# A change to a kernel

A Trainium2 kernel in Tile for eight cores. Each change is traced through the code before it is run; then its result is given, and at the end why.

## The inputs

From the reference program:

~~~python
kernel_name = 'mk_xattn_ffn_d1_seqx_r4_626ebd'
~~~

The reference program's inputs, by name, type and shape, before any split over the cores:

~~~text
x: bfloat16 [2, 512, 512]
ctx_512: bfloat16 [2, 1024, 128]
L0_xattn_Wq: bfloat16 [2048, 512]
L0_xattn_w_kc_q: bfloat16 [16, 128, 384]
L0_xattn_w_kc_kv: bfloat16 [16, 128, 128]
L0_xattn_W_qr: bfloat16 [16, 384, 64]
L0_xattn_W_kr: bfloat16 [16, 128, 64]
L0_xattn_Wo: bfloat16 [512, 2048]
L0_ffn_gate_w: bfloat16 [2048, 512]
L0_ffn_gate_b: bfloat16 [2048]
L0_ffn_val_w: bfloat16 [2048, 512]
L0_ffn_val_b: bfloat16 [2048]
L0_ffn_out_w: bfloat16 [512, 2048]
L0_ffn_out_b: bfloat16 [512]
~~~

## The kernel

This version passes the check below.

~~~python
import ml_dtypes
import numpy as np
import concourse.bass as bass
import concourse.tile as tile
from concourse import mybir
from concourse.libnrt import PhysicalAddress, logical_to_physical_core_id
from concourse.kernels.custom_comms.operand import get_peer_info
BF = mybir.dt.bfloat16
F8 = mybir.dt.float8e4
F32 = mybir.dt.float32
OP = mybir.AluOpType
AF = mybir.ActivationFunctionType
AX = mybir.AxisListType
ET = mybir.EngineType
HS = ("core_b", "hbm")
ALL = ("core_a", "core_b", "hbm")
ZLO = 1e-20
ZHI = 1e30
GE = (ET.PE, ET.DVE, ET.Activation, ET.Pool, ET.SP)
MAGIC = 12582912.0
GROUP = [list(range(8))]
def input_shard_spec():
    return {
        "x": ("core_a", None, None),
        "ctx_512": ("core_a", None, None),
        "L0_xattn_Wq": (HS, None),
        "L0_xattn_w_kc_q": (HS, None, None),
        "L0_xattn_w_kc_kv": (HS, None, None),
        "L0_xattn_W_qr": (HS, None, None),
        "L0_xattn_W_kr": (HS, None, None),
        "L0_xattn_Wo": (None, HS),
        "L0_ffn_gate_w": (ALL, None),
        "L0_ffn_val_w": (ALL, None),
        "L0_ffn_out_w": (None, ALL),
    }
def _q_tables():
    inv = (1.0 / 10000.0 ** (np.arange(0, 384, 2, dtype=np.float32) / np.float32(384))).astype(np.float32)
    f = np.arange(512, dtype=np.float32)[:, None] * inv[None, :]
    sin = np.repeat(np.sin(f), 2, axis=-1).T
    cos = np.repeat(np.cos(f), 2, axis=-1).T
    sp = np.concatenate([sin[192:], -sin[:192]], axis=0)
    t = np.stack([cos.reshape(3, 128, 512), sp.reshape(3, 128, 512)])
    return np.ascontiguousarray(t.transpose(2, 1, 0, 3)).astype(ml_dtypes.bfloat16)
def _kv_tables():
    inv = (1.0 / 10000.0 ** (np.arange(0, 128, 2, dtype=np.float32) / np.float32(128))).astype(np.float32)
    f = np.arange(1024, dtype=np.float32)[:, None] * inv[None, :]
    sin = np.repeat(np.sin(f), 2, axis=-1)
    cos = np.repeat(np.cos(f), 2, axis=-1)
    sg = np.concatenate([-sin[:, :64], sin[:, 64:]], axis=1)
    t = np.stack([cos, sg]).reshape(2, 128, 8, 128)
    return np.ascontiguousarray(t.transpose(1, 0, 2, 3)).astype(ml_dtypes.bfloat16)
def _route(arm, r):
    lg = arm.logical - arm.logical % 8 + r
    pa = PhysicalAddress.from_phys(logical_to_physical_core_id(lg, arm.node_id_4), node_id=arm.node_id_4)
    return get_peer_info(arm.pa, pa)
def _some_engines(mask, n, start):
    bits = [i for i in range(16) if mask >> i & 1]
    return sum(1 << bits[(start + k) % len(bits)] for k in range(n))
def kernel(tc: tile.TileContext, ins: dict, outs: list) -> None:
    nc = tc.nc
    V, A, T, G, SP = nc.vector, nc.scalar, nc.tensor, nc.gpsimd, nc.sync
    out = outs[0]
    qtab_d = nc.inline_tensor(_q_tables(), name="qtab")
    kvtab_d = nc.inline_tensor(_kv_tables(), name="kvtab")
    ident_d = nc.inline_tensor(np.eye(128).astype(ml_dtypes.bfloat16), name="identc")
    with (
        tc.tile_pool(name="w", bufs=1) as W,
        tc.tile_pool(name="work", bufs=2) as K,
        tc.tile_pool(name="ptp", bufs=4) as PTP,
        tc.tile_pool(name="ps_s", bufs=3, space=bass.MemoryType.PSUM) as PS,
        tc.tile_pool(name="ps_a", bufs=1, space=bass.MemoryType.PSUM) as PA,
        tc.tile_pool(name="ps_c", bufs=3, space=bass.MemoryType.PSUM) as PC,
        tc.manual_schedule(engines={ET.PE, ET.DVE, ET.Activation, ET.SP, ET.Pool}),
    ):
        xt = W.tile([128, 4, 512], BF, name="xt", tag="e6")
        xr = ins["x"][0, :, :].rearrange("(t p) d -> p t d", p=128)
        ident = W.tile([128, 128], BF, name="ident")
        wq = W.tile([128, 4, 512], BF, name="wq", tag="e7")
        wqs = ins["L0_xattn_Wq"][:, :].rearrange("(h p) d -> p h d", p=128)
        wqr = W.tile([128, 4, 3, 64], BF, name="wqr")
        wkr = W.tile([128, 4, 64], BF, name="wkr")
        wkcq = W.tile([128, 4, 384], BF, name="wkcq")
        wkcqs = ins["L0_xattn_w_kc_q"][:, :, :].rearrange("h k q -> k h q")
        ctx = W.tile([128, 8, 128], BF, name="ctx")
        kvtab = W.tile([128, 2, 8, 128], BF, name="kvtab_s", tag="e8")
        qtab = W.tile([128, 3, 2, 512], BF, name="qtab_s", tag="e1")
        SP.dma_start(out=xt[:, 0, :], in_=xr[:, 0, :])
        A.dma_start(out=xt[:, 1, :], in_=xr[:, 1, :])
        SP.dma_start(out=wq[:, 0, :], in_=wqs[:, 0, :])
        A.dma_start(out=ident[:], in_=ident_d[:])
        SP.dma_start(out=xt[:, 2, :], in_=xr[:, 2, :])
        A.dma_start(out=xt[:, 3, :], in_=xr[:, 3, :])
        SP.dma_start(out=ctx[:], in_=ins["ctx_512"][0, :, :].rearrange("(p b) d -> p b d", p=128))
        SP.dma_start(out=wqr[:], in_=ins["L0_xattn_W_qr"][:, :, :].rearrange("h (p c) r -> p h c r", c=3))
        SP.dma_start(out=wkr[:], in_=ins["L0_xattn_W_kr"][:, :, :].rearrange("h d r -> d h r"))
        SP.dma_start(out=kvtab[:], in_=kvtab_d[:])
        SP.dma_start(out=wkcq[:, 0, :], in_=wkcqs[:, 0, :])
        for c in range(3):
            SP.dma_start(out=qtab[:, c, :, :], in_=qtab_d[:, c, :, :])
        SP.dma_start(out=wq[:, 1:4, :], in_=wqs[:, 1:4, :])
        SP.dma_start(out=wkcq[:, 1:4, :], in_=wkcqs[:, 1:4, :])
        wgv = W.tile([128, 2, 2, 512], BF, name="wgv", tag="e2")
        for i, n in enumerate(("L0_ffn_gate_w", "L0_ffn_val_w")):
            SP.dma_start(out=wgv[:, i, :, :], in_=ins[n][:, :].rearrange("(j p) d -> p j d", p=128))
        wout = W.tile([128, 4, 256], BF, name="wout")
        SP.dma_start(out=wout[:], in_=ins["L0_ffn_out_w"][:, :].rearrange("(o p) h -> p o h", p=128))
        wkv = W.tile([128, 4, 128], BF, name="wkv")
        SP.dma_start(out=wkv[:], in_=ins["L0_xattn_w_kc_kv"][:, :, :].rearrange("h k d -> k h d"))
        wo = W.tile([128, 4, 512], BF, name="wo")
        SP.dma_start(out=wo[:], in_=ins["L0_xattn_Wo"][:, :].rearrange("(o p) h -> p o h", p=128))
        pid = SP.partition_id()
        grp = SP.snap(pid % 4)
        xown = W.tile([128, 512], BF, name="xown")
        SP.dma_start(out=xown[:], in_=ins["x"][0, bass.ds(grp * 128, 128), :])
        gbr = W.tile([2, 2048], BF, name="gbr")
        vb = W.tile([128, 2048], BF, name="vb")
        ob = W.tile([128, 512], BF, name="ob")
        SP.dma_start(out=ob[:], in_=ins["L0_ffn_out_b"][:].unsqueeze(0).partition_broadcast(128))
        SP.dma_start(out=gbr[:], in_=ins["L0_ffn_gate_b"][:].unsqueeze(0).partition_broadcast(2))
        SP.dma_start(out=vb[:], in_=ins["L0_ffn_val_b"][:].unsqueeze(0).partition_broadcast(128))
        negh = W.tile([128, 4], F32, name="negh")
        V.memset(negh[:], -0.5)
        onesf = W.tile([128, 128], F32, name="onesf")
        V.memset(onesf[:], 1.0)
        c128 = W.tile([128, 1], F32, name="c128")
        V.memset(c128[:], 128.0)
        wz = W.tile([128, 512], BF, name="wz")
        V.memset(wz[:], 0.0)
        kvr = W.tile([128, 8, 136], BF, name="kvr")
        G.memset(kvr[:, :, 128:129], 1.0)
        dum = W.tile([128, 1], F32, name="dum")
        A.activation(out=dum[:], in_=negh[:, 0:1], func=AF.Exp)
        def psc(dt=F32):
            return PC.tile([128, 512] if dt == F32 else [128, 1024], dt, tag="c", name="psc")
        def warm(n, m=512, pool=None):
            if pool is None:
                wp = PA.tile([128, 512], F32, tag="av", name="wp")
            else:
                wp = PS.tile([128, 512], F32, tag="sc", name="wp")
            for _ in range(n):
                T.matmul(wp[:, 0:m], lhsT=wz[:, 0:128], rhs=wz[:, 0:m], start=True, stop=True)
        def a4(ap, a=4):
            return ap.rearrange("p (a b) -> p a b", a=a)
        def ecopy(eng, dst, srct):
            if eng is A:
                A.copy(out=dst, in_=srct)
            else:
                V.tensor_copy(out=dst, in_=srct)
        wqc = W.tile([128, 4, 512], BF, name="wqc", tag="e5")
        wqm = W.tile([128, 4], F32, name="wqm")
        wqT = W.tile([128, 4, 512], BF, name="wqT")
        wqrT = W.tile([128, 2, 448], BF, name="wqrT")
        wkrT = W.tile([128, 2, 128], BF, name="wkrT")
        wfold = W.tile([128, 4, 6, 128], BF, name="wfold")
        woT = W.tile([128, 4, 512], BF, name="woT")
        vo = W.tile([128, 4, 512], BF, name="vo")
        starts = [0, 128, 256, 192, 320, 64]
        def wq_tr(h, eng=None):
            pt = psc(BF)
            for d in range(4):
                T.transpose(pt[:, d * 128 : (d + 1) * 128], wqc[:, h, d * 128 : (d + 1) * 128], ident[:])
            if eng is V:
                V.tensor_copy(out=wqT[:, :, h * 128 : (h + 1) * 128], in_=a4(pt[:, 0:512]))
            else:
                A.copy(out=wqT[:, :, h * 128 : (h + 1) * 128], in_=a4(pt[:, 0:512]))
        def rope_tr(p, eng):
            pt = psc(BF)
            for c in range(3):
                for j in range(2):
                    T.transpose(
                        pt[64 * j : 64 * j + 64, c * 128 : (c + 1) * 128], wqr[:, 2 * p + j, c, :], ident[:]
                    )
            T.transpose(
                pt[:, 384:512], wkr[:, 2 * p : 2 * p + 2, :].rearrange("p h r -> p (h r)"), ident[:]
            )
            ecopy(eng, wqrT[:, p, 0:384].rearrange("p (a c) -> p c a", c=3), a4(pt[:, 0:384], 3))
            ecopy(eng, wkrT[:, p, :], pt[:, 384:512])
            ecopy(eng, wqrT[:, p, 384:448], wqrT[:, p, 0:64])
        def fold(h, eng):
            lo = 64 * (h % 2)
            for part in range(2):
                pf = psc()
                for c in range(3):
                    s0 = starts[part * 3 + c]
                    T.matmul(
                        pf[:, c * 128 : (c + 1) * 128],
                        lhsT=wqrT[lo : lo + 64, h // 2, s0 : s0 + 128],
                        rhs=wkrT[lo : lo + 64, h // 2, :], start=True, stop=True,
                    )
                dst = wfold[:, h, part * 3 : part * 3 + 3, :]
                if eng is A:
                    A.copy(out=dst, in_=a4(pf[:, 0:384], 3))
                else:
                    V.tensor_copy(out=dst, in_=a4(pf[:, 0:384], 3))
        def vo_tr(h, eng):
            pt = psc(BF)
            for o in range(4):
                T.transpose(pt[:, o * 128 : (o + 1) * 128], wo[:, o, h * 128 : (h + 1) * 128], ident[:])
            ecopy(eng, woT[:, h, :], pt[:, 0:512])
        def vo_mm(h, eng):
            pf = psc()
            T.matmul(pf[:], lhsT=wkv[:, h, :], rhs=woT[:, h, :], start=True, stop=True)
            ecopy(eng, vo[:, h, :], pf[:])
        lnT = W.tile([128, 4, 512], BF, name="lnT", tag="f1")
        qpT = W.tile([128, 4, 512], BF, name="qpT")
        st_q = {}
        def qhk(h):
            pq = psc()
            for d in range(4):
                T.matmul(
                    pq[:], lhsT=wqT[:, d, h * 128 : (h + 1) * 128], rhs=lnT[:, d, :], start=d == 0, stop=d == 3
                )
            qT = K.tile([128, 512], BF, name="qT")
            A.copy(out=qT[:], in_=pq[:])
            st_q["qT"] = qT
            st_q["u"] = K.tile([128, 3, 2, 512], BF, name="u")
        def qbig(h, c):
            pb = psc()
            T.matmul(pb[:], lhsT=wkcq[:, h, c * 128 : (c + 1) * 128], rhs=st_q["qT"][:], start=True, stop=True)
            qb = K.tile([128, 512], BF, name="qb")
            A.copy(out=qb[:], in_=pb[:])
            for k in range(2):
                V.tensor_tensor(out=st_q["u"][:, c, k, :], in0=qb[:], in1=qtab[:, c, k, :], op=OP.mult)
        def qrot(h, cs):
            if 0 in cs:
                st_q["pq2"] = psc()
            pq2 = st_q["pq2"]
            for c in cs:
                for k in range(2):
                    T.matmul(
                        pq2[:], lhsT=wfold[:, h, k * 3 + c, :], rhs=st_q["u"][:, c, k, :],
                        start=k + c == 0, stop=k + c == 3,
                    )
            if 2 in cs:
                V.tensor_tensor(out=qpT[:, h, :], in0=pq2[:], in1=rbc[:], op=OP.mult)
        mv = W.tile([128, 4, 2], F32, name="mv")
        ve = W.tile([128, 4], F32, name="ve")
        rstd = W.tile([128, 4], F32, name="rstd")
        rbc = W.tile([128, 512], F32, name="rbc")
        identf = W.tile([128, 128], F32, name="identf")
        def ln_stats(t):
            st = K.tile([128, 6], F32, name="st")
            V.bn_stats(out=st[:], in_=xt[:, t, :])
            V.bn_aggr(out=mv[:, t, :], in_=st[:])
        def ln_rstd():
            V.tensor_scalar(out=ve[:], in0=mv[:, :, 1], scalar1=1e-5, scalar2=None, op0=OP.add)
            G.tensor_tensor(out=rstd[:], in0=ve[:], in1=negh[:], op=OP.pow)
        def ln_bcast():
            pr = psc()
            for t in range(4):
                T.matmul(
                    pr[:, t * 128 : (t + 1) * 128], lhsT=rstd[:, t : t + 1].broadcast_to([128, 128]), rhs=identf[:],
                    start=True, stop=True,
                )
            A.copy(out=rbc[:], in_=pr[:])
        def x_tr(t):
            pt = psc(BF)
            for d in range(4):
                T.transpose(pt[:, d * 128 : (d + 1) * 128], xt[:, t, d * 128 : (d + 1) * 128], ident[:])
            A.copy(out=lnT[:, :, t * 128 : (t + 1) * 128], in_=a4(pt[:, 0:512]))
        pq0 = PS.tile([128, 512], F32, tag="sc", name="pq0")
        def qhk0(t):
            for d in range(4):
                T.matmul(
                    pq0[:, t * 128 : (t + 1) * 128], lhsT=wqT[:, d, 0:128], rhs=lnT[:, d, t * 128 : (t + 1) * 128],
                    start=d == 0, stop=d == 3,
                )
        ln_stats(0)
        ln_stats(1)
        stw = K.tile([128, 6], F32, name="st")
        mvw = W.tile([128, 2], F32, name="mvw")
        V.bn_stats(out=stw[:], in_=wq[:, 0, :])
        V.bn_aggr(out=mvw[:], in_=stw[:])
        V.tensor_scalar(out=wqc[:, 0, :], in0=wq[:, 0, :], scalar1=mvw[:, 0:1], scalar2=None, op0=OP.subtract)
        V.tensor_copy(out=identf[:], in_=ident[:])
        ln_stats(2)
        ln_stats(3)
        ln_rstd()
        kt = W.tile([128, 8, 128], BF, name="kt")
        kc = W.tile([128, 8, 128], BF, name="kc")
        G.tensor_tensor(out=kt[:, :, 0:64], in0=ctx[:, :, 64:128], in1=kvtab[:, 1, :, 0:64], op=OP.mult)
        fall = [W.tile([128, 8, 256], BF, name="fall%d" % f) for f in range(2)]
        G.memset(fall[0][:], 0.0)
        warm(6)
        x_tr(0)
        x_tr(1)
        warm(1)
        x_tr(2)
        wq_tr(0)
        x_tr(3)
        warm(1)
        for t in range(4):
            qhk0(t)
        st_q["qT"] = K.tile([128, 512], BF, name="qT")
        st_q["u"] = K.tile([128, 3, 2, 512], BF, name="u")
        A.copy(out=st_q["qT"][:], in_=pq0[:])
        rope_tr(0, A)
        warm(1)
        V.tensor_tensor(out=kt[:, :, 64:128], in0=ctx[:, :, 0:64], in1=kvtab[:, 1, :, 64:128], op=OP.mult)
        V.tensor_tensor(out=kc[:], in0=ctx[:], in1=kvtab[:, 0, :, :], op=OP.mult)
        qbig(0, 0)
        V.tensor_tensor(out=kvr[:, :, 0:128], in0=kc[:], in1=kt[:], op=OP.add)
        kvrT = W.tile([128, 1024], BF, name="kvrT")
        qbig(0, 1)
        fold(0, A)
        qbig(0, 2)
        ln_bcast()
        pk = psc(BF)
        for b in range(8):
            T.transpose(pk[:, b * 128 : (b + 1) * 128], kvr[:, b, 0:128], ident[:])
        A.copy(out=kvrT[:, 0:512], in_=pk[:, 0:512])
        qrot(0, (0, 1, 2))
        A.copy(out=kvrT[:, 512:1024], in_=pk[:, 512:1024])
        rope_tr(1, A)
        def wq_center(h):
            junk = K.tile([128, 1024], BF, name="junk", tag="ka")
            A.activation(out=junk[:, 0:512], in_=wq[:, h, :], func=AF.Identity, accum_out=wqm[:, h : h + 1])
            eng = V if h == 1 else G
            eng.tensor_scalar(
                out=wqm[:, h : h + 1], in0=wqm[:, h : h + 1], scalar1=1.0 / 512, scalar2=None, op0=OP.mult
            )
            eng.tensor_scalar(
                out=wqc[:, h, :], in0=wq[:, h, :], scalar1=wqm[:, h : h + 1], scalar2=None, op0=OP.subtract
            )
        wq_center(1)
        G.memset(fall[1][:], 0.0)
        wsrc = (wgv[:, 0, :, :], wgv[:, 1, :, :], wout[:, :, :])
        asum = W.tile([128, 3], F32, name="asum")
        hp = W.tile([128, 3], F32, name="hp")
        hn = W.tile([128, 3], F32, name="hn")
        gsc = W.tile([128, 3], F32, name="gsc")
        wgvT = W.tile([128, 2, 4, 256], BF, name="wgvT")
        woutT = W.tile([128, 2, 512], BF, name="woutT")
        wgvA = [W.tile([128, 8, 4, 256], BF, name="wgvA%d" % i) for i in range(2)]
        woutA = W.tile([128, 8, 2, 512], BF, name="woutA")
        def gam_sum(i, eng):
            if eng is A:
                junk = K.tile([128, 1024], BF, name="junk", tag="ka")
                A.activation(
                    out=junk[:], in_=wsrc[i].rearrange("p a b -> p (a b)"), func=AF.Abs,
                    accum_out=asum[:, i : i + 1],
                )
                return
            V.tensor_reduce(
                out=asum[:, i : i + 1], in_=wsrc[i].rearrange("p a b -> p (a b)"), axis=AX.X, op=OP.add,
                apply_absolute_value=True,
            )
        gall = W.tile([16, 8, 3], F32, name="gall")
        def gam_send():
            pg = psc()
            T.matmul(pg[0:16, 0:3], lhsT=onesf[:, 0:16], rhs=asum[:], start=True, stop=True)
            gs = W.tile([16, 3], F32, name="gs")
            V.tensor_copy(out=gs[:], in_=pg[0:16, 0:3])
            with tc.collective(replica_groups=GROUP, shared_outs=[gall[:]], sems=1) as cc:
                inc = cc.remote_dma_broadcast_einops(
                    gall[:], gs[:], remote_sem=cc.sems[0], repeat="R p f -> S p R f"
                )
                cc.wait_inc(cc.sems[0], inc, acquire=[gall[:]])
        def gam_get():
            pg2 = psc()
            T.matmul(
                pg2[:, 0:24], lhsT=onesf[0:16, :], rhs=gall[:].rearrange("p a b -> p (a b)"), start=True, stop=True
            )
            gam = W.tile([128, 3], F32, name="gam")
            V.tensor_reduce(out=gam[:], in_=pg2[:, 0:24].rearrange("p (r f) -> p f r", f=3), axis=AX.X, op=OP.add)
            V.tensor_scalar(
                out=gam[:], in0=gam[:], scalar1=1.0 / (16 * 2048 * 512), scalar2=1e-5, op0=OP.mult, op1=OP.max
            )
            V.tensor_scalar(out=hp[:], in0=gam[:], scalar1=0.5, scalar2=None, op0=OP.mult)
            V.tensor_scalar(out=hn[:], in0=gam[:], scalar1=-0.5, scalar2=None, op0=OP.mult)
            V.tensor_scalar(out=gsc[:], in0=gam[:], scalar1=1.0 / 127.0, scalar2=None, op0=OP.mult)
        st_w = {}
        def tern_q(i):
            sf = wsrc[i].rearrange("p a b -> p (a b)")
            lo = K.tile([128, 1024], BF, name="tlo", tag="ka")
            hi = K.tile([128, 1024], BF, name="thi", tag="kc")
            qw = K.tile([128, 1024], BF, name="qw", tag="kb")
            V.tensor_scalar(out=lo[:], in0=sf, scalar1=hn[:, i : i + 1], scalar2=None, op0=OP.is_lt)
            V.tensor_scalar(out=hi[:], in0=sf, scalar1=hp[:, i : i + 1], scalar2=None, op0=OP.is_gt)
            V.tensor_tensor(out=qw[:], in0=hi[:], in1=lo[:], op=OP.subtract)
            st_w[i] = qw
        def tern_t(i):
            qw = st_w[i]
            pt = psc(BF)
            if i < 2:
                for d in range(4):
                    for j in range(2):
                        T.transpose(
                            pt[:, d * 256 + j * 128 : d * 256 + (j + 1) * 128],
                            qw[:, j * 512 + d * 128 : j * 512 + (d + 1) * 128], ident[:],
                        )
                V.tensor_copy(out=wgvT[:, i, :, :].rearrange("p a b -> p (a b)"), in_=pt[:])
            else:
                for j in range(2):
                    for o in range(4):
                        T.transpose(
                            pt[:, j * 512 + o * 128 : j * 512 + (o + 1) * 128],
                            qw[:, o * 256 + j * 128 : o * 256 + (j + 1) * 128], ident[:],
                        )
                V.tensor_copy(out=woutT[:].rearrange("p a b -> p (a b)"), in_=pt[:])
        def gather(dst, srct):
            with tc.collective(replica_groups=GROUP, shared_outs=[dst], sems=1) as cc:
                inc = cc.remote_dma_broadcast_einops(dst, srct, remote_sem=cc.sems[0], repeat="R p f -> S p R f")
                cc.wait_inc(cc.sems[0], inc, acquire=[dst])
        def gather_w(i):
            gather(
                wgvA[i][:].rearrange("p r b c -> p r (b c)"), wgvT[:, i, :, :].rearrange("p b c -> p (b c)")
            )
        def gather_o():
            gather(woutA[:].rearrange("p r a b -> p r (a b)"), woutT[:].rearrange("p a b -> p (a b)"))
        ctxA = W.tile([128, 4, 3, 128], BF, name="ctxA")
        ctxB = W.tile([128, 512], BF, name="ctxB")
        zA = W.tile([128, 3, 4], F32, name="zA")
        zB = W.tile([128, 4], F32, name="zB")
        st_a = {}
        def S(h, lb):
            sc = PS.tile([128, 512], F32, tag="sc", name="sc")
            T.matmul(sc[:], lhsT=kvrT[:, lb * 128 : (lb + 1) * 128], rhs=qpT[:, h, :], start=True, stop=True)
            pe = PTP.tile([128, 512], BF, name="pe")
            A.activation(out=pe[:], in_=sc[:], func=AF.Exp)
            st_a[lb] = pe
        def AV(h, lb):
            if lb == 0:
                st_a["av"] = PA.tile([128, 4, 256], F32, tag="av", name="av")
            av = st_a["av"]
            for sb in range(4):
                T.matmul(
                    av[:, sb, 0:129], lhsT=st_a[lb][:, sb * 128 : (sb + 1) * 128], rhs=kvr[:, lb, 0:129],
                    start=lb == 0 and sb % 2 == 0, stop=lb == 7 and sb % 2 == 1,
                )
        def norm(h):
            av = st_a["av"]
            rz = K.tile([128, 4], F32, name="rz")
            V.reciprocal(out=rz[:], in_=av[:, :, 128])
            cn = K.tile([128, 4, 128], BF, name="cn")
            for f in range(2) if h == 3 else [slice(0, 4)]:
                fs = slice(2 * f, 2 * f + 2) if h == 3 else f
                n = 2 if h == 3 else 4
                V.tensor_tensor(
                    out=cn[:, fs, :], in0=av[:, fs, 0:128],
                    in1=rz[:, fs].unsqueeze(2).broadcast_to([128, n, 128]), op=OP.mult,
                )
            V.tensor_copy(out=zA[:, h, :] if h < 3 else zB[:], in_=av[:, :, 128])
            st_a["cn"] = cn
        def cn_tr(h):
            pt = psc(BF)
            for sb in range(4):
                T.transpose(pt[:, sb * 128 : (sb + 1) * 128], st_a["cn"][:, sb, :], ident[:])
            V.tensor_copy(out=ctxA[:, :, h, :], in_=a4(pt[:, 0:512]))
        def run(fs):
            for f in fs:
                f[0](*f[1:])
        rcA = W.tile([128, 4, 3, 128], BF, name="rcA")
        rcB = W.tile([128, 4, 128], BF, name="rcB")
        voA = []
        st_c = {}
        def open_group():
            voA.extend(W.tile([128, 4, 512], BF, name="voA%d" % g, tag=t) for g, t in enumerate(("e6", "e7", "e5", "e8")))
            st_c["cm"] = tc.collective(
                replica_groups=GROUP, shared_outs=[rcA[:], rcB[:]] + [v[:] for v in voA], sems=3, stream="p"
            )
            st_c["cc"] = st_c["cm"].__enter__()
        def group_send(i, srcf, dstf):
            cc = st_c["cc"]
            for arm in tc.SwitchCoreId([ET.Pool], n=128):
                r = arm.logical % 8
                base = r - r % 4
                trs = []
                for j in range(4):
                    pi = _route(arm, base + j)
                    trs.append(
                        bass.RemoteDMATransfer(
                            dma_engine_mask=_some_engines(pi.peer_dma_mask, 4, 4 * j),
                            srcs=[srcf(j)],
                            dsts=[bass.Dst(dstf(r % 4), rid=pi.peer_routing_id, pnc=pi.peer_pid,
                                           write_sem=cc.sems[i].sem)],
                        )
                    )
                cc.remote_dma_fused(trs)
        def vo_send():
            open_group()
            group_send(
                0, lambda j: vo[:].rearrange("p a b -> p (a b)"), lambda g: voA[g][:].rearrange("p a b -> p (a b)")
            )
        zst = {}
        def guard(z, n, tag):
            c1 = W.tile([128, n], F32, name="zc1" + tag)
            c2 = W.tile([128, n], F32, name="zc2" + tag)
            zcn = W.tile([128, 1], F32, name="zcn" + tag)
            V.tensor_scalar(out=c1[:], in0=z, scalar1=ZLO, scalar2=None, op0=OP.is_ge)
            V.scalar_tensor_tensor(
                out=c2[:], in0=z, scalar=ZHI, in1=c1[:], op0=OP.is_le, op1=OP.mult, accum_out=zcn[:]
            )
            zst[tag] = zcn
        def flag(tag):
            pz = PC.tile([128, 512], F32, tag="c", name="pz")
            T.matmul(pz[0:1, 0:1], lhsT=zst[tag][:], rhs=onesf[:, 0:1], start=True, stop=True)
            zi = W.tile([1, 1], mybir.dt.int32, name="zi" + tag)
            V.tensor_copy(out=zi[:], in_=pz[0:1, 0:1])
            zst[tag] = zi
        def fallback(off, qs, dst):
            m2 = K.tile([128, 2], F32, name="m2")
            nm = K.tile([128, 1], F32, name="nm")
            for f in range(2):
                sc = PC.tile([128, 512], F32, tag="c", name="scf")
                T.matmul(sc[:], lhsT=qs, rhs=kvrT[:, 512 * f : 512 * f + 512], start=True, stop=True)
                V.tensor_reduce(out=m2[:, f : f + 1], in_=sc[:], axis=AX.X, op=OP.max)
            V.tensor_reduce(out=nm[:], in_=m2[:], axis=AX.X, op=OP.max)
            V.tensor_scalar(out=nm[:], in0=nm[:], scalar1=-1.0, scalar2=None, op0=OP.mult)
            pf = K.tile([128, 1024], BF, name="pf", tag="ka")
            for f in range(2):
                sc = PC.tile([128, 512], F32, tag="c", name="scf")
                T.matmul(sc[:], lhsT=qs, rhs=kvrT[:, 512 * f : 512 * f + 512], start=True, stop=True)
                A.activation(out=pf[:, 512 * f : 512 * f + 512], in_=sc[:], func=AF.Exp, bias=nm[:])
            pT = psc(BF)
            for lb in range(8):
                T.transpose(pT[:, lb * 128 : (lb + 1) * 128], pf[:, lb * 128 : (lb + 1) * 128], ident[:])
            pfT = K.tile([128, 1024], BF, name="pfT", tag="kb")
            V.tensor_copy(out=pfT[:], in_=pT[:])
            avf = psc()
            for lb in range(8):
                T.matmul(
                    avf[:, 0:129], lhsT=pfT[:, lb * 128 : (lb + 1) * 128], rhs=kvr[:, lb, 0:129],
                    start=lb == 0, stop=lb == 7,
                )
            rzf = K.tile([128, 1], F32, name="rzf")
            V.reciprocal(out=rzf[:], in_=avf[:, 128:129])
            cnf = K.tile([128, 128], BF, name="cnf")
            V.tensor_scalar(out=cnf[:], in0=avf[:, 0:128], scalar1=rzf[:], scalar2=None, op0=OP.mult)
            pc = psc(BF)
            T.transpose(pc[:, 0:128], cnf[:], ident[:])
            V.tensor_copy(out=dst, in_=pc[:, 0:128])
        def redo(tag, full, hs):
            good = nc.values_load(zst[tag][0:1, 0:1], engines=GE, min_val=0, max_val=full)
            with tc.If(good < full):
                with tc.For_i(0, 4, 1) as it:
                    off = it * 128
                    for h in hs:
                        if h == 3:
                            dst = ctxB[:, bass.ds(off, 128)]
                        else:
                            dst = ctxA[:].rearrange("p a b c -> p (a b c)")[:, bass.ds(it * 384 + h * 128, 128)]
                        fallback(off, qpT[:, h, bass.ds(off, 128)], dst)
        def guard_a():
            guard(zA[:].rearrange("p a b -> p (a b)"), 12, "a")
        def send_a():
            redo("a", 1536, (0, 1, 2))
            group_send(
                1, lambda j: ctxA[:, j, :, :].rearrange("p a b -> p (a b)"),
                lambda g: rcA[:, g, :, :].rearrange("p a b -> p (a b)"),
            )
        fills = {
            0: {2: [(wq_tr, 1, V), (wq_center, 2), (gam_sum, 0, V), (gam_sum, 1, V)],
                4: [(fold, 1, V), (gam_sum, 2, A)], 9: [(wq_tr, 2), (gam_send,), (vo_tr, 0, V)]},
            1: {2: [(fold, 2, V), (wq_center, 3)], 4: [(gam_get,), (tern_q, 0)], 8: [(tern_t, 0), (gather_w, 0)],
                9: [(wq_tr, 3), (vo_mm, 0, A)]},
            2: {2: [(fold, 3, V), (vo_tr, 1, V)], 3: [(vo_mm, 1, V)], 4: [(vo_tr, 2, A)], 5: [(vo_mm, 2, V)],
                8: [(vo_tr, 3, A)], 9: [(vo_mm, 3, V), (vo_send,)]},
            3: {2: [(tern_q, 1)], 4: [(tern_t, 1)], 3: [(tern_q, 2), (guard_a,)], 5: [(flag, "a")], 6: [(tern_t, 2)], 8: [(send_a,)]},
        }
        for h in range(4):
            def fill(k):
                run(fills[h].get(k, []))
            more = h < 3
            for lb in range(3):
                S(h, lb)
            if h > 0:
                cn_tr(h - 1)
            if 0 < h < 3:
                qhk(h + 1)
            fill(2)
            AV(h, 0)
            S(h, 3)
            fill(3)
            AV(h, 1)
            if h == 0:
                qhk(h + 1)
            S(h, 4)
            fill(4)
            if more:
                qbig(h + 1, 0)
            AV(h, 2)
            S(h, 5)
            fill(5)
            if more:
                qbig(h + 1, 1)
            AV(h, 3)
            S(h, 6)
            fill(6)
            if more:
                qbig(h + 1, 2)
            AV(h, 4)
            S(h, 7)
            if more:
                qrot(h + 1, (0, 1))
            AV(h, 5)
            if more:
                qrot(h + 1, (2,))
            fill(8)
            AV(h, 6)
            fill(9)
            AV(h, 7)
            norm(h)
        guard(zB[:], 4, "b")
        for f in range(2):
            warm(2 - f, pool=PS)
            pt = PS.tile([128, 1024], BF, tag="sc", name="pt3")
            for k in range(2):
                T.transpose(pt[:, k * 128 : (k + 1) * 128], st_a["cn"][:, 2 * f + k, :], ident[:])
            ecopy((A, V)[f], ctxB[:, 256 * f : 256 * f + 256], pt[:, 0:256])
        flag("b")
        redo("b", 512, (3,))
        group_send(2, lambda j: ctxB[:, j * 128 : (j + 1) * 128], lambda g: rcB[:, g, :])
        st_c["cc"].wait_inc(st_c["cc"].sems[0], 16, acquire=[v[:] for v in voA])
        st_c["cc"].wait_inc(st_c["cc"].sems[1], 16, acquire=[rcA[:]])
        st_c["cc"].wait_inc(st_c["cc"].sems[2], 16, acquire=[rcB[:]])
        st_c["cm"].__exit__(None, None, None)
        gather_w(1)
        gather_o()
        A.activation(out=dum[:], in_=negh[:, 0:1], func=AF.Silu)
        xs = psc()
        T.matmul(xs[:], lhsT=ident[:], rhs=xown[:], start=True, stop=False)
        for g in range(4):
            for h in range(3):
                T.matmul(xs[:], lhsT=rcA[:, g, h, :], rhs=voA[g][:, h, :], start=False, stop=False)
        for g in range(4):
            T.matmul(xs[:], lhsT=rcB[:, g, :], rhs=voA[g][:, 3, :], start=False, stop=g == 3)
        st2 = W.tile([128, 6], F32, name="st2")
        mv2 = W.tile([128, 2], F32, name="mv2")
        V.bn_stats(out=st2[:], in_=xs[:])
        V.bn_aggr(out=mv2[:], in_=st2[:])
        ve2 = W.tile([128, 1], F32, name="ve2")
        rs2 = W.tile([128, 1], F32, name="rs2")
        rl2 = W.tile([128, 1], F32, name="rl2")
        r127 = W.tile([128, 1], F32, name="r127")
        V.tensor_scalar(out=ve2[:], in0=mv2[:, 1:2], scalar1=1e-5, scalar2=None, op0=OP.add)
        G.tensor_tensor(out=rs2[:], in0=ve2[:], in1=negh[:, 0:1], op=OP.pow)
        G.tensor_scalar(out=rl2[:], in0=rs2[:], scalar1=127.0 * 1e5, scalar2=None, op0=OP.mult)
        xc = W.tile([128, 512], F32, name="xc", tag="e5")
        V.tensor_scalar(out=xc[:], in0=xs[:], scalar1=mv2[:, 0:1], scalar2=None, op0=OP.subtract)
        mx = W.tile([128, 1], F32, name="mx")
        V.tensor_reduce(out=mx[:], in_=xc[:], axis=AX.X, op=OP.max, apply_absolute_value=True)
        imx = W.tile([128, 1], F32, name="imx")
        V.reciprocal(out=imx[:], in_=mx[:])
        sx = W.tile([128, 1], F32, name="sx")
        V.tensor_scalar(out=sx[:], in0=imx[:], scalar1=127.0, scalar2=rl2[:], op0=OP.mult, op1=OP.min)
        warm(17)
        xq = W.tile([128, 512], BF, name="xq")
        xq1 = W.tile([128, 512], F32, name="xq1", tag="e4")
        xqT = W.tile([128, 4, 128], BF, name="xqT")
        xb = W.tile([128, 512], F32, name="xb", tag="e8")
        sls = [slice(0, 256), slice(256, 512)]
        for sl in sls:
            V.tensor_scalar(out=xq1[:, sl], in0=xc[:, sl], scalar1=sx[:], scalar2=127.0, op0=OP.mult, op1=OP.min)
        for sl in sls:
            V.tensor_scalar(out=xq1[:, sl], in0=xq1[:, sl], scalar1=-128.0, scalar2=MAGIC, op0=OP.max, op1=OP.add)
        for sl in sls:
            V.tensor_scalar(out=xq[:, sl], in0=xq1[:, sl], scalar1=MAGIC, scalar2=None, op0=OP.subtract)
        gx = W.tile([128, 1], F32, name="gx")
        V.tensor_scalar(out=gx[:], in0=mx[:], scalar1=rs2[:], scalar2=1e-5, op0=OP.mult, op1=OP.max)
        sgv = W.tile([128, 2], F32, name="sgv")
        V.tensor_scalar(out=sgv[:], in0=gsc[:, 0:2], scalar1=gx[:], scalar2=None, op0=OP.mult)
        for f in range(2):
            pt = psc(BF)
            for d in range(2):
                T.transpose(
                    pt[:, d * 128 : (d + 1) * 128], xq[:, f * 256 + d * 128 : f * 256 + (d + 1) * 128], ident[:]
                )
            A.copy(out=xqT[:, 2 * f : 2 * f + 2, :].rearrange("p a b -> p (a b)"), in_=pt[:, 0:256])
        warm(2)
        isg = W.tile([128, 1], F32, name="isg")
        V.reciprocal(out=isg[:], in_=sgv[:, 0:1])
        hl = W.tile([128, 2], BF, name="hl")
        V.tensor_copy(out=hl[:, 0:1], in_=isg[:])
        V.tensor_tensor(out=hl[:, 1:2], in0=isg[:], in1=hl[:, 0:1], op=OP.subtract)
        hlT = W.tile([2, 128], BF, name="hlT")
        hh = W.tile([128, 4, 512], F32, name="hh", tag="e1")
        hm = W.tile([128, 5], F32, name="hm")
        hf = hh[:].rearrange("p a b -> p (a b)")
        x3 = W.tile([128, 512], F32, name="x3", tag="e4")
        A.copy(out=x3[:], in_=xs[:])
        G.tensor_tensor(out=xb[:], in0=x3[:], in1=ob[:], op=OP.add)
        chunks = ((0, 512), (512, 512), (1024, 512), (1536, 256), (1792, 256))
        def hmax(c):
            c0, w = chunks[c]
            V.tensor_reduce(
                out=hm[:, c : c + 1], in_=hf[:, c0 : c0 + w], axis=AX.X, op=OP.max, apply_absolute_value=True
            )
        for c, (c0, w) in enumerate(chunks):
            cs = slice(c0, c0 + w)
            ga = PS.tile([128, 512], F32, tag="sc", name="ga")
            va = psc()
            def wsl(i, d):
                if w == 512:
                    return wgvA[i][:, 2 * c : 2 * c + 2, d, :]
                return wgvA[i][:, c0 // 256, d, :]
            def val_mm():
                for d in range(4):
                    T.matmul(va[:, 0:w], lhsT=xqT[:, d, :], rhs=wsl(1, d), start=d == 0, stop=d == 3)
            if c < 3:
                val_mm()
            if c == 0:
                ph = psc(BF)
                T.transpose(ph[0:2, 0:128], hl[:], ident[:])
                V.tensor_copy(out=hlT[:], in_=ph[0:2, 0:128])
            for d in range(4):
                T.matmul(ga[:, 0:w], lhsT=xqT[:, d, :], rhs=wsl(0, d), start=d == 0, stop=False)
            T.matmul(ga[:, 0:w], lhsT=hlT[:], rhs=gbr[:, cs], start=False, stop=True)
            if c >= 3:
                val_mm()
            g2 = K.tile([128, 512], F32, name="g2", tag="kb")
            v1 = K.tile([128, 512], F32, name="v1", tag="kc")
            A.activation(out=g2[:, 0:w], in_=ga[:, 0:w], func=AF.Silu, scale=sgv[:, 0:1])
            V.scalar_tensor_tensor(
                out=v1[:, 0:w], in0=va[:, 0:w], scalar=sgv[:, 1:2], in1=vb[:, cs], op0=OP.mult, op1=OP.add
            )
            if c > 0:
                hmax(c - 1)
            V.tensor_tensor(out=hf[:, cs], in0=g2[:, 0:w], in1=v1[:, 0:w], op=OP.mult)
        hmax(4)
        mh = W.tile([128, 1], F32, name="mh")
        V.tensor_reduce(out=mh[:], in_=hm[:], axis=AX.X, op=OP.max)
        imh = W.tile([128, 1], F32, name="imh")
        V.reciprocal(out=imh[:], in_=mh[:])
        sh = W.tile([128, 1], F32, name="sh")
        V.tensor_scalar(out=sh[:], in0=imh[:], scalar1=127.0, scalar2=127.0 * 1e5, op0=OP.mult, op1=OP.min)
        warm(13)
        hqT = W.tile([128, 16, 128], BF, name="hqT", tag="f1")
        po = [PA.tile([128, 512], F32, tag="av", name="po2a"), PS.tile([128, 512], F32, tag="sc", name="po2b")]
        q1 = [K.tile([128, 512], F32, name="q1", tag=("ka", "kb", "kb", "kc")[c]) for c in range(4)]
        hq = [K.tile([128, 512], BF, name="hq", tag=("qT", "qT", "qb", "qb")[c]) for c in range(4)]
        pts = {}
        def q_r(c):
            A.activation(out=q1[c][:], in_=hh[:, c, :], func=AF.Relu, scale=sh[:], bias=c128[:])
        def q_v(c):
            if c == 0:
                for sl in sls:
                    V.tensor_scalar(
                        out=q1[0][:, sl], in0=hh[:, 0, sl], scalar1=sh[:], scalar2=127.0, op0=OP.mult, op1=OP.min
                    )
                for sl in sls:
                    V.tensor_scalar(
                        out=q1[0][:, sl], in0=q1[0][:, sl], scalar1=-128.0, scalar2=MAGIC, op0=OP.max, op1=OP.add
                    )
                for sl in sls:
                    V.tensor_scalar(out=hq[0][:, sl], in0=q1[0][:, sl], scalar1=MAGIC, scalar2=None, op0=OP.subtract)
            else:
                V.tensor_scalar(out=q1[c][:], in0=q1[c][:], scalar1=255.0, scalar2=MAGIC, op0=OP.min, op1=OP.add)
                V.tensor_scalar(
                    out=hq[c][:], in0=q1[c][:], scalar1=MAGIC + 128.0, scalar2=None, op0=OP.subtract
                )
        def q_t(c):
            pts[c] = psc(BF)
            for j in range(4):
                T.transpose(pts[c][:, j * 128 : (j + 1) * 128], hq[c][:, j * 128 : (j + 1) * 128], ident[:])
        def q_e(c, eng):
            dst = hqT[:, 4 * c : 4 * c + 4, :].rearrange("p a b -> p (a b)")
            if eng is A:
                A.copy(out=dst, in_=pts[c][:, 0:512])
            else:
                V.tensor_copy(out=dst, in_=pts[c][:, 0:512])
        def q_m(c):
            for f in range(2):
                for j in range(4):
                    k = 4 * c + j
                    T.matmul(
                        po[f][:, 0:256], lhsT=hqT[:, k, :], rhs=woutA[:, k // 2, k % 2, 256 * f : 256 * f + 256],
                        start=k == 0, stop=k == 15,
                    )
        def q_mm(ks):
            for k in ks:
                for f in range(2):
                    T.matmul(
                        po[f][:, 0:256], lhsT=hqT[:, k, :], rhs=woutA[:, k // 2, k % 2, 256 * f : 256 * f + 256],
                        start=k == 0, stop=k == 15,
                    )
        q_r(1)
        q_r(2)
        q_v(0)
        for f in range(2):
            pts[0] = psc(BF)
            for j in range(2):
                T.transpose(pts[0][:, j * 128 : (j + 1) * 128], hq[0][:, 256 * f + j * 128 : 256 * f + (j + 1) * 128],
                            ident[:])
            ecopy(A, hqT[:, 2 * f : 2 * f + 2, :].rearrange("p a b -> p (a b)"), pts[0][:, 0:256])
        q_r(3)
        q_v(1)
        q_v(2)
        warm(1, pool=PS)
        q_mm((0, 1))
        q_t(1)
        q_e(1, V)
        q_mm((2, 3))
        q_t(2)
        q_e(2, A)
        q_v(3)
        q_mm((4, 5, 6, 7))
        q_t(3)
        q_e(3, V)
        q_mm((8, 9, 10, 11))
        q_m(3)
        so = W.tile([128, 1], F32, name="so")
        V.tensor_scalar(out=so[:], in0=mh[:], scalar1=1e-5, scalar2=gsc[:, 2:3], op0=OP.max, op1=OP.mult)
        fin = W.tile([128, 2, 256], BF, name="fin")
        oview = out[:, :, :].rearrange("b (g p) d -> p (b g) d", p=128)
        for f in range(2):
            V.scalar_tensor_tensor(
                out=fin[:, f, :], in0=po[f][:, 0:256], scalar=so[:], in1=xb[:, 256 * f : 256 * f + 256],
                op0=OP.mult, op1=OP.add,
            )
        with tc.collective(
            replica_groups=GROUP, shared_outs=[fall[0][:], fall[1][:]], sems=2, stream="f"
        ) as cc:
            for arm in tc.SwitchCoreId([ET.Pool], n=128):
                r = arm.logical % 8
                pi = _route(arm, 0)
                for f in range(2):
                    cc.remote_dma(
                        fall[f][:, r, :], fin[:, f, :], remote_sem=cc.sems[f], pid=pi.peer_pid,
                        routing_id=pi.peer_routing_id,
                        dma_engine_mask=_some_engines(pi.peer_dma_mask, 8, 0),
                    )
                if r == 0:
                    for f in range(2):
                        cc.wait_inc(cc.sems[f], 64, acquire=[fall[f][:]])
        for f in range(2):
            (SP if f == 0 else A).dma_start(out=oview[:, :, 256 * f : 256 * f + 256], in_=fall[f][:])
~~~

## The check

Each version is built for the chip and then run in the instruction-level simulator with its race detector on. The run must end, and the outputs must be finite and agree with the reference within bounds. A version can fail by a data race, a semaphore race, a deadlock, NaN or inf, wrong values, a read of memory that it has not written, or a refusal by the build. The simulator fills memory that was never written with NaN and refuses most reads of bytes that still belong to an earlier tile. Tile gives a tile its slot at its first write; tiles of one tag take their slots in the order in which the code first writes them, while other ready work may be reordered; a deadlock over slots is found when the kernel is built.

## Change 1, to the kernel above

~~~diff
--- before.py
+++ after.py
@@ -411,7 +411,6 @@
         ctxA = W.tile([128, 4, 3, 128], BF, name="ctxA")
         ctxB = W.tile([128, 512], BF, name="ctxB")
         zA = W.tile([128, 3, 4], F32, name="zA")
-        zB = W.tile([128, 4], F32, name="zB")
         st_a = {}
         def S(h, lb):
             sc = PS.tile([128, 512], F32, tag="sc", name="sc")
@@ -432,6 +431,8 @@
             av = st_a["av"]
             rz = K.tile([128, 4], F32, name="rz")
             V.reciprocal(out=rz[:], in_=av[:, :, 128])
+            if h == 3:
+                guard(av[:, :, 128], 4, "b")
             cn = K.tile([128, 4, 128], BF, name="cn")
             for f in range(2) if h == 3 else [slice(0, 4)]:
                 fs = slice(2 * f, 2 * f + 2) if h == 3 else f
@@ -440,7 +441,8 @@
                     out=cn[:, fs, :], in0=av[:, fs, 0:128],
                     in1=rz[:, fs].unsqueeze(2).broadcast_to([128, n, 128]), op=OP.mult,
                 )
-            V.tensor_copy(out=zA[:, h, :] if h < 3 else zB[:], in_=av[:, :, 128])
+            if h < 3:
+                V.tensor_copy(out=zA[:, h, :], in_=av[:, :, 128])
             st_a["cn"] = cn
         def cn_tr(h):
             pt = psc(BF)
@@ -454,10 +456,12 @@
         rcB = W.tile([128, 4, 128], BF, name="rcB")
         voA = []
         st_c = {}
+        w1v = wgvA[1][:].rearrange("p r b c -> p r (b c)")
+        wov = woutA[:].rearrange("p r a b -> p r (a b)")
         def open_group():
             voA.extend(W.tile([128, 4, 512], BF, name="voA%d" % g, tag=t) for g, t in enumerate(("e6", "e7", "e5", "e8")))
             st_c["cm"] = tc.collective(
-                replica_groups=GROUP, shared_outs=[rcA[:], rcB[:]] + [v[:] for v in voA], sems=3, stream="p"
+                replica_groups=GROUP, shared_outs=[rcA[:], rcB[:], w1v, wov] + [v[:] for v in voA], sems=5, stream="p"
             )
             st_c["cc"] = st_c["cm"].__enter__()
         def group_send(i, srcf, dstf):
@@ -477,6 +481,9 @@
                         )
                     )
                 cc.remote_dma_fused(trs)
+        def wcast(i, dst, srct):
+            cc = st_c["cc"]
+            cc.remote_dma_broadcast_einops(dst, srct, remote_sem=cc.sems[3 + i], repeat="R p f -> S p R f")
         def vo_send():
             open_group()
             group_send(
@@ -492,11 +499,11 @@
                 out=c2[:], in0=z, scalar=ZHI, in1=c1[:], op0=OP.is_le, op1=OP.mult, accum_out=zcn[:]
             )
             zst[tag] = zcn
-        def flag(tag):
+        def flag(tag, eng):
             pz = PC.tile([128, 512], F32, tag="c", name="pz")
             T.matmul(pz[0:1, 0:1], lhsT=zst[tag][:], rhs=onesf[:, 0:1], start=True, stop=True)
             zi = W.tile([1, 1], mybir.dt.int32, name="zi" + tag)
-            V.tensor_copy(out=zi[:], in_=pz[0:1, 0:1])
+            ecopy(eng, zi[:], pz[0:1, 0:1])
             zst[tag] = zi
         def fallback(off, qs, dst):
             m2 = K.tile([128, 2], F32, name="m2")
@@ -556,7 +563,8 @@
                 9: [(wq_tr, 3), (vo_mm, 0, A)]},
             2: {2: [(fold, 3, V), (vo_tr, 1, V)], 3: [(vo_mm, 1, V)], 4: [(vo_tr, 2, A)], 5: [(vo_mm, 2, V)],
                 8: [(vo_tr, 3, A)], 9: [(vo_mm, 3, V), (vo_send,)]},
-            3: {2: [(tern_q, 1)], 4: [(tern_t, 1)], 3: [(tern_q, 2), (guard_a,)], 5: [(flag, "a")], 6: [(tern_t, 2)], 8: [(send_a,)]},
+            3: {2: [(guard_a,)], 3: [(flag, "a", V)], 5: [(send_a,), (tern_q, 1)], 6: [(tern_q, 2)],
+                9: [(tern_t, 1)]},
         }
         for h in range(4):
             def fill(k):
@@ -601,30 +609,40 @@
             fill(9)
             AV(h, 7)
             norm(h)
-        guard(zB[:], 4, "b")
+        xs = psc()
+        T.matmul(xs[:], lhsT=ident[:], rhs=xown[:], start=True, stop=False)
+        flag("b", A)
+        def xs_mm(g, h):
+            T.matmul(
+                xs[:], lhsT=rcA[:, g, h, :] if h < 3 else rcB[:, g, :], rhs=voA[g][:, h, :], start=False,
+                stop=g == 3 and h == 3,
+            )
+        cc = st_c["cc"]
+        cc.wait_inc(cc.sems[0], 16, acquire=[v[:] for v in voA])
+        cc.wait_inc(cc.sems[1], 16, acquire=[rcA[:]])
         for f in range(2):
-            warm(2 - f, pool=PS)
+            if f == 0:
+                for h in range(3):
+                    xs_mm(0, h)
+            else:
+                xs_mm(1, 0)
             pt = PS.tile([128, 1024], BF, tag="sc", name="pt3")
             for k in range(2):
                 T.transpose(pt[:, k * 128 : (k + 1) * 128], st_a["cn"][:, 2 * f + k, :], ident[:])
             ecopy((A, V)[f], ctxB[:, 256 * f : 256 * f + 256], pt[:, 0:256])
-        flag("b")
         redo("b", 512, (3,))
         group_send(2, lambda j: ctxB[:, j * 128 : (j + 1) * 128], lambda g: rcB[:, g, :])
-        st_c["cc"].wait_inc(st_c["cc"].sems[0], 16, acquire=[v[:] for v in voA])
-        st_c["cc"].wait_inc(st_c["cc"].sems[1], 16, acquire=[rcA[:]])
-        st_c["cc"].wait_inc(st_c["cc"].sems[2], 16, acquire=[rcB[:]])
-        st_c["cm"].__exit__(None, None, None)
-        gather_w(1)
-        gather_o()
+        wcast(0, wgvA[1][:].rearrange("p r b c -> p r (b c)"), wgvT[:, 1, :, :].rearrange("p b c -> p (b c)"))
+        for g in range(1, 4):
+            for h in range(3):
+                if g > 1 or h > 0:
+                    xs_mm(g, h)
+        tern_t(2)
+        wcast(1, woutA[:].rearrange("p r a b -> p r (a b)"), woutT[:].rearrange("p a b -> p (a b)"))
+        cc.wait_inc(cc.sems[2], 16, acquire=[rcB[:]])
+        for g in range(4):
+            xs_mm(g, 3)
         A.activation(out=dum[:], in_=negh[:, 0:1], func=AF.Silu)
-        xs = psc()
-        T.matmul(xs[:], lhsT=ident[:], rhs=xown[:], start=True, stop=False)
-        for g in range(4):
-            for h in range(3):
-                T.matmul(xs[:], lhsT=rcA[:, g, h, :], rhs=voA[g][:, h, :], start=False, stop=False)
-        for g in range(4):
-            T.matmul(xs[:], lhsT=rcB[:, g, :], rhs=voA[g][:, 3, :], start=False, stop=g == 3)
         st2 = W.tile([128, 6], F32, name="st2")
         mv2 = W.tile([128, 2], F32, name="mv2")
         V.bn_stats(out=st2[:], in_=xs[:])
@@ -680,6 +698,9 @@
         x3 = W.tile([128, 512], F32, name="x3", tag="e4")
         A.copy(out=x3[:], in_=xs[:])
         G.tensor_tensor(out=xb[:], in0=x3[:], in1=ob[:], op=OP.add)
+        cc.wait_inc(cc.sems[3], 16, acquire=[w1v])
+        cc.wait_inc(cc.sems[4], 16, acquire=[wov])
+        st_c["cm"].__exit__(None, None, None)
         chunks = ((0, 512), (512, 512), (1024, 512), (1536, 256), (1792, 256))
         def hmax(c):
             c0, w = chunks[c]
~~~

### Trace

1. The diff, hunk by hunk.
- `zB` is removed (16 bytes per partition).
- `norm` at `h == 3` calls `guard(av[:, :, 128], 4, "b")` on the PSUM tile. The `zA` copy stays for `h < 3`.
- `w1v` and `wov` become views of `wgvA[1]` and `woutA`. They join `shared_outs` of the stream "p" collective, and `sems` goes from 3 to 5.
- `wcast(i, ...)` is a new broadcast with `cc.sems[3 + i]`.
- `flag` takes an engine.
- The fills of `h == 3` are reordered, and `(tern_t, 2)` leaves them.
- The tail opens `xs` early, waits on sems 0 and 1 before `ctxB`, interleaves the `xs_mm` calls, and sends with `wcast` instead of `gather_w(1)` and `gather_o()`.
- The waits on sems 3 and 4 and `__exit__` move to just before `chunks`.

2. Guard on PSUM. `av[:, :, 128]` is [128, 4] with a step of 256 fp32. The first instruction has one PSUM input. The second has `in0=z` in PSUM and `in1=c1[:]` in SBUF. The Trainium skill's PSUM page allows VectorE one tensor input from PSUM, so both are legal. `guard` is defined below `norm`, but is looked up when `norm(3)` is called, after its definition. Z is written by `AV(3, 7)` before it. The full count is 128 × 4 = 512, which matches `redo("b", 512, (3,))`. This closes.

3. `flag("b", A)` runs `A.copy` from one fp32 PSUM element into an int32 SBUF tile. The value is an integer of at most 512, so the cast is exact. `zst["b"]` holds `zcn` before the matmul and `zi` before `redo`. This closes.

4. Fills for `h == 3`. Fill 2 is `guard_a`: `zA` has its third row from `norm(2)`. Fill 3 is `flag "a"`. Fill 5 is `send_a`, which loads `zi` written at fill 3; `ctxA` for h = 2 was written by `cn_tr(2)` before fill 2. Then come `tern_q(1)` at 5, `tern_q(2)` at 6 and `tern_t(1)` at 9. Each producer precedes its consumer. The open accumulation in `av` spans the `If`, whose fallback uses only tag "c" banks.

5. Tag "kb", two slots: does holding `qw` of 2 across `redo("b")` starve `pfT`? The first writes run `qw(0)`, three `pfT` in `send_a`, `qw(1)`, `qw(2)`, then `pfT` of `redo("b")`. `qw(0)` is finished by `tern_t(0)` in h = 1. `qw(1)` is last read by `tern_t(1)` at fill 9, before the `If`. So `pfT` can take that slot while `qw(2)` keeps the other until `tern_t(2)`. Only one `pfT` exists in that loop body. Tags "ka" and "kc" hold only finished tiles by then. This closes.

6. PSUM tag "c", three slots. `xs` holds one from after `norm(3)` to `A.copy(out=x3[:], in_=xs[:])`. The other two serve `pz`, then inside the fallback `scf`, `scf`, `pT`, `avf`, `pc`, each evacuated before the slot is needed two tiles later. Then `tern_t(2)` takes one. Later `psc` calls for `xqT` had the same neighbour `xs` alive. No tile waits on a later instruction. Tag "sc" now holds two `pt3` tiles with the `warm` tiles gone, which only lowers demand.

7. Accumulation in `xs`. The first matmul has `start=True` and its own bank, so no other `start` clears its bits. The pairs issued are (0,0), (0,1), (0,2), then (1,0). The loop `range(1, 4)` with `if g > 1 or h > 0` gives (1,1), (1,2), (2,0..2), (3,0..2). Last come (0..3, 3), and `stop` is true only for (3,3), the final one. All 16 products appear once. `rcB` is read only after the wait on sem 2.

8. Order among cores. Each core issues send 0 at h = 2, fill 9, send 1 at h = 3, fill 5, then waits on sems 0 and 1, then send 2, broadcast 3, broadcast 4, the wait on 2, and the waits on 3 and 4. Every send precedes the waits that peers need it for. Could a wait on sem 1 hold up something needed by a peer's send 1? Send 1 depends on `ctxA` and `zi`, and on no wait on sem 1. No cycle appears.

9. The constant 16 for sems 3 and 4. `gather` uses the returned `inc`, while `wcast` drops it and the code waits for 16. In `group_send` each of four senders uses four engines, and the wait is 16; in the output send, eight senders use eight engines each, and the wait is 64. So each engine adds one. The broadcast has eight senders; if its 16 engines are shared over eight destinations, two per destination, the total is 8 × 2 = 16. The body of the broadcast is left out, so this count fits but is not shown.

10. Data of the broadcasts. `wgvT[:, 1]` is written by the V copy of `tern_t(1)` before `wcast(0)`; `woutT` by `tern_t(2)` before `wcast(1)`. `wgvA[1]` and `woutA` have tags of their own and no earlier accessor, so offering them to peers at `open_group` exposes nothing live. The views given to `acquire` name the same bytes as the destinations. `val_mm` and the `po` matmuls come after both waits.

11. Late exit against slot reuse. `xc` takes tag "e5" from `voA[2]` and `xb` tag "e8" from `voA[3]`, both before `__exit__`. Peers' writes to those buffers were counted by sem 0, and the last local readers, `xs_mm(2, 3)` and `xs_mm(3, 3)`, precede `xs` being read by V. Only if `__exit__` itself touched the shared outputs would `xc` wait on a later instruction. That body is left out, while the printed acquisitions all lie at the `wait_inc` lines.

12. Names and removed waits. The module-level `cc` is not captured by `gather`, `gam_send`, `group_send` or `wcast`, which bind their own. The three removed waits reappear for sems 0, 1 and 2, and the two waits inside the removed gathers become those on sems 3 and 4. All five come before the exit. Space shrinks by 32 bytes per partition.

13. Weighing. No step reaches a failure on the printed lines. The riskiest new accesses are the `val_mm` reads of `wgvA[1]`, closed by `cc.wait_inc(cc.sems[3], 16, acquire=[w1v])` if 16 is the full count, and the early reuse of the "e5" and "e8" slots before the exit. If the count were larger, a race would come first; if the exit held the slots, a deadlock at the build. The forecast is a pass.

Verdict before the run: it passes the check (chance of passing: 71 in 100).

### Result

The version deadlocked.

~~~text
concourse.bass_interp.DeadlockException: Deadlock detected!
Tile scf_1415 (needed by I-1400, BassTileConditionalBlock from kernel.py::542) is waiting for a slot of tag 'c' of pool 'ps_c' (bufs=3); only 1 of that tag's slots is held (by psc_1366), but this control-flow block can't start until as many are free as its body uses.
If the tiles on a line above must be live at the same time, raise bufs= for their tag or give some of them another tag.
Core 0, ins I-1457, BassTileSwitchBlock from kernel.py::469 deadlocked waiting for instruction I-1456, InstTensorCopy from kernel.py::539 to complete in instruction I-1457
Core 0, ins I-1457, BassTileSwitchBlock from kernel.py::469 deadlocked waiting for instruction I-1400, BassTileConditionalBlock from kernel.py::542 to start in instruction I-1457
Core 0, ins I-1586, InstRemoteDMABroadcastHostgenTriggerAnt from kernel.py::486 deadlocked waiting for instruction I-1564, InstRemoteDMAHostgenTriggerAnt from kernel.py::483 to start in instruction I-1586
Core 0, ins I-1586, InstRemoteDMABroadcastHostgenTriggerAnt from kernel.py::486 deadlocked waiting for instruction I-1476, InstRemoteDMAHostgenTriggerAnt from kernel.py::483 to start in instruction I-1586
Core 0, ins I-1586, InstRemoteDMABroadcastHostgenTriggerAnt from kernels/tile_own_12ff3070cf
~~~

## Trying a fix

The message says that the conditional block I-1400, which is the `If` in `redo`, cannot start: its body needs all 3 slots of tag 'c' free, and psc_1366 holds 1. The held tile is `xs = psc()`, which the change opens before `redo("b", 512, (3,))` and reads last in `A.copy(out=x3[:], in_=xs[:])`. One fallback first writes four `scf`, `pT`, `avf` and `pc`, seven tiles on three slots. Step 6 let them rotate over two slots, but a block reserves what its body uses before it starts. The lines for I-1457 and I-1586 are the sends queued behind it; the last line is cut. `xs` can therefore stand outside tag 'c'. PSUM is full: 3 + 2 + 3 banks. Tag "av" is taken by `warm(17)` while `xs` lives; tag "sc" has three slots, and the body uses none.

~~~diff
--- before.py
+++ after.py
@@ -610,5 +610,5 @@
             AV(h, 7)
             norm(h)
-        xs = psc()
+        xs = PS.tile([128, 512], F32, tag="sc", name="xs")
         T.matmul(xs[:], lhsT=ident[:], rhs=xown[:], start=True, stop=False)
         flag("b", A)
~~~

All three slots of tag "c" are free at the second `If` once `pz` is copied. Tag "sc" holds `xs` and two `pt3`, three in all, and `xs` is last read before the first `ga`. No PSUM is added. `qw` of 2 keeps one of two "kb" slots over the `If`, whose body writes one `pfT`. The broadcasts count 8 × 2 = 16. The remaining risk is a fault this one hid, chiefly the late exit beside reuse of "e5" and "e8". Chance of passing: 77 in 100.

The patched version passed the check.

The run confirms that moving `xs` to tag "sc" cures the fault, and that the late exit brings none in this check; the patched version was not run on a chip. No explicit wait or dependency is added, and the early `xs_mm` calls stay. It gives up the spare slot of "sc": `xs` and two `pt3` fill it. Opening `xs` after `redo("b", 512, (3,))` would also mend it, but gives up the products before the block.

## Why change 1 failed

The deciding rule comes from the message: a control-flow block starts only when as many slots are free as its body uses. The wait could not end, because `xs` is freed after products that read `rcB`. In this kernel those products and `group_send(2, ...)`, which sends `ctxB`, are written after the block, and `tc.manual_schedule` keeps each engine's written order around it. Before the change `xs = psc()` came after `redo("b", 512, (3,))`, so no tag "c" tile lived across it.

On a chip. The build stops while the instructions are being ordered, so no program exists and nothing reaches a chip.

The trace in hindsight. Step 6 went wrong at "each evacuated before the slot is needed two tiles later". It let the fallback's tiles rotate beside `xs`, as if the `If` took its slots one tile at a time. Tile schedules an `If` as one discrete unit, so the body's use should have been set against the two slots that `xs` leaves. Its sentence "No tile waits on a later instruction" is false for that block.

Step 8's "No cycle appears" followed sends and waits only, and left out that the release of `xs` depends on the block. It also treats `wait_inc` as stopping a core; by default it declares a count for the buffers in `acquire=` and does not itself stop a core.

Step 9's total of 16 is right for a `repeat=` push, eight senders adding 2 each. Step 12's "module-level `cc`" is a local of `kernel`. The deadlock that steps 11 and 13 feared at the exit did not occur: the patched version keeps the late exit and passes. Step 13's "No step reaches a failure on the printed lines" rests on step 6 and is false with it.

To carry over. When a tile's life is extended across a control-flow block such as `tc.If`, add the slots of its tag that the body uses to those held across the block by tiles that the body does not use, and compare the sum with `bufs`. If it is larger, check whether the release of a held tile depends on the block or on anything that must follow it.
